# A change to a kernel

A Trainium2 kernel in raw Bass. Each change is traced through the code before it is run; then its result is given, and at the end why.

## The inputs

From the reference program:

~~~python
kernel_name = 'mk_adaln_attn_ffn_d2_seqx_r4_74af43'
~~~

The reference program's inputs, by name, type and shape:

~~~text
x: float32 [4, 512, 512]
fside_BxSxS_0: float32 [4, 512, 512]
cond_512: float32 [4, 128]
L0_cond_w: float32 [512]
L0_cond_u: float32 [512]
L0_attn_in_proj_w: float32 [2320, 512]
L0_attn_conv_w: float32 [1280, 4]
L0_attn_conv_b: float32 [1280]
L0_attn_dt_bias: float32 [16]
L0_attn_A_log: float32 [16]
L0_attn_D_skip: float32 [16]
L0_attn_norm_w: float32 [1024]
L0_attn_out_proj_w: float32 [512, 1024]
L0_cond2_w: float32 [512]
L0_cond2_u: float32 [512]
L0_ffn_gate_w: float32 [8, 512]
L0_ffn_gate_b: float32 [8]
L0_ffn_w1: float32 [8, 1024, 512]
L0_ffn_b1: float32 [8, 1024]
L0_ffn_w2: float32 [8, 512, 512]
L0_ffn_b2: float32 [8, 512]
L1_cond_w: float32 [512]
L1_cond_u: float32 [512]
L1_attn_w_q: float32 [512, 2048]
L1_attn_w_kv: float32 [512, 1024]
L1_attn_w_dense: float32 [2048, 512]
L1_cond2_w: float32 [512]
L1_cond2_u: float32 [512]
L1_ffn_gate_w: float32 [1408, 512]
L1_ffn_up_w: float32 [1408, 512]
L1_ffn_down_w: float32 [512, 1408]
L1_ffn_gate_s: float32 [1408]
L1_ffn_up_s: float32 [1408]
L1_ffn_down_s: float32 [512]
~~~

## The kernel

This version passes the check below. Parts that the changes do not touch are left out, as marked.

~~~python
from contextlib import ExitStack
import numpy as np
import concourse.bass as bass
from concourse import mybir
F32, F32R, BF16, I32 = mybir.dt.float32, mybir.dt.float32r, mybir.dt.bfloat16, mybir.dt.int32
ALU, ACT, AX = mybir.AluOpType, mybir.ActivationFunctionType, mybir.AxisListType
P = 128
BATCH, T, C = 4, 512, 512
KC = C // P
TB = T // P
N_GATES = 4
TILES = BATCH * KC
EXP30 = float(np.exp(np.float32(30.0)))
HEADS_M, HD, D_IN = 16, 64, 1024
XC = D_IN // P
N_CONV = XC + 2
IN_COLS = 2 * D_IN + 2 * P + HEADS_M
# ... lines 18 to 20 left out
E, I_MOE = 8, 512
M_PIECES, M_PIECE = 3, KC * I_MOE
MOE_W = M_PIECES * M_PIECE
TOKENS = BATCH * T
NT = TOKENS // P
NBLK = (2 * TOKENS + E * (P - 1)) // P
# ... lines 27 to 33 stand in the diff
GROUPS, HPG, DH = 4, 4, 128
SCALE = DH ** -0.5
NI = GROUPS * BATCH
A_K, A_V, A_Q = 0, C, 2 * C
# ... lines 38 to 40 left out
FS = 11
# ... lines 42 to 45 left out
for _name, _n in (("u", 16), ("w", 16), ("conv_w", 4 * N_CONV), ("conv_b", N_CONV), ("norm_w", XC), ("d_skip", XC),
                  ("gate_s", FS), ("up_s", FS), ("down_s", KC)):
# ... lines 48 to 51 left out
G_VEC = KC
G_MAMBA = 4
G_MOE = 1 + G_MAMBA * BATCH
MOE_BLOCKS = 6
G_ATT = G_MOE + NBLK // MOE_BLOCKS + 1
N_PAIRS = (N_GATES * TILES - G_VEC) // 2
LATE = 2
ATT = 3
# ... lines 60 to 63 left out
def network(nc, xT, fT, condT, cols_d, rows_d, w_in_d, w_out_d, moe_d, gw_d, bias_d, rc_d, att_d, ffn_d, outT):
    g_dram = nc.dram_tensor("gates", (N_GATES * TILES, P, T), F32, kind="Internal").ap()
# ... lines 66 to 70 left out
    with ctx:
        def sem(name):
            return ctx.enter_context(nc.semaphore(name))
        def sb(name, shape, dt=F32, stack=ctx):
            return stack.enter_context(nc.sbuf_tensor(name, shape, dt))
# ... lines 76 to 83 left out
        gw = sb("gw", [P, KC, E])
        ident = sb("ident", [P, P])
        ident_b = sb("ident_b", [P, P], BF16)
        ones = sb("ones", [P, P])
        sel_h = sb("sel_h", [P, HEADS_M], F32R)
        causal_b = sb("causal_b", [P, P], BF16)
# ... lines 90 to 97 left out
        bank = [ctx.enter_context(nc.psum_tensor(f"bank{i}", [P, 512], F32)) for i in range(8)]
        def col(name, i):
            return cols[:, COLS[name] + i:COLS[name] + i + 1]
        condT_s = sb("condT_s", [P, BATCH])
# ... lines 102 to 106 left out
        g_v = sb("g_v", [P, 4, T], F32, gs_)
        g_eu = sb("g_eu", [P, 2, T], F32, gs_)
        g_s = sb("g_s", [P, 2, 2, T], F32, gs_)
        with ExitStack() as s:
            w_out = sb("w_out", [P, XC, C], F32, s)
# ... lines 112 to 115 left out
            w_in = sb("w_in", [P, KC, IN_COLS], F32, s)
# ... lines 117 to 140 left out
        with ExitStack() as s:
            m_stage = sb("m_stage", [P, MOE_W], F32, s)
            mw = sb("mw", [P, 2, 2, MOE_W], F32R, s)
            ug = sb("ug", [P, 3, C], F32, s)
            bu_hi = sb("bu_hi", [P, KC, P], F32R, s)
            bu_lo = sb("bu_lo", [P, KC, P], F32R, s)
            m_t = sb("m_t", [P, I_MOE], F32, s)
            m_y = sb("m_y", [P, I_MOE], F32, s)
# ... lines 149 to 173 stand in the diff
                ut = sb("ut", [P, 4, C], F32, s2)
            with ExitStack() as s2:
                oh_r = sb("oh_r", [P, 2 * NT, P], BF16, s2)
                oh_j = sb("oh_j", [P, 2 * NT, NBLK], F32, s2)
                oh_v = sb("oh_v", [P, 2 * NT, 2, NBLK], BF16, s2)
        gs_.close()
        with ExitStack() as s:
# ... lines 181 to 208 left out
            with ExitStack() as s2:
# ... lines 210 to 214 left out
                f_u = sb("f_u", [P, T], F32, s2)
                f_y = sb("f_y", [P, T], F32, s2)
# ... lines 217 to 223 stand in the diff
        g_clamped, ob_read = sem("g_clamped"), sem("ob_read")
        g_exp, g_vec, g_pool, pre_in = sem("g_exp"), sem("g_vec"), sem("g_pool"), sem("pre_in")
# ... lines 226 to 228 left out
        dve_step = sem("dve_step")
# ... lines 230 to 238 left out
            sem("sq_done"), sem("ssq_done"), sem("rms_done"))
        out_done, x_added = sem("out_done"), sem("x_added")
# ... lines 241 to 251 stand in the diff
            sem("tu_done"), sem("bu_hi_ready"), sem("bu_split"), sem("g_done"), sem("l2_done"), sem("m_tanh"), sem("m_act"),
            sem("y_ready"), sem("ty_done"), sem("by_hi_ready"), sem("y_split"), sem("dn_done"), sem("out_copied"))
# ... lines 254 to 271 left out
        FIRST, FIRST_DMA = 1, 16
        PJ, R0, R1, EB, YD, YO, SM = bank[0:2], bank[2], bank[3], bank[4], bank[5], bank[6], bank[7]
        OB = (*PJ, R0, R1)
        XB = YD, YO
        RB = (R0, R1), PJ
# ... lines 277 to 283 stand in the diff
        FG, FU, FD = bank[0:2], bank[2:4], bank[4:8]
        S_AT = [(2, 256, 256), (2, 0, 256), (1, 0, 384), (0, 0, 512)]
        PR_AT = [0, 128, 384, 768]
        def tok(b):
            return bass.ds(b * T, T)
        def three(out, hi_w, lo_w, hi_x, lo_x, start, stop):
# ... lines 290 to 299 stand in the diff
            def inc(self, ins):
                ins.then_inc(self.s, 1)
                self.n += 1
# ... lines 303 to 307 left out
        T_GROUP = [(0, 512, 0), (1, 512, 512), (0, 256, 1024)]
        PT_AT = [(0, 512), (512, 384), (1024, 256), (896, 128)]
        N_MASKS = 10 + 5 + 4
        DVE_MAMBA = 67
# ... lines 312 to 328 left out
        def g_load(eng, k, s):
            eng.wait_ge(g_out[min(s, LATE)], g_uses(k, s) * 16 + FIRST_DMA)
            src = fT[bass.ds((k * 2 + G_VEC) % TILES, 2)].rearrange("o p t -> p o t")
# ... lines 332 to 387 left out
        def gate_inverse(eng, k, s, half=None):
# ... lines 389 to 445 left out
        def _(sp):
# ... lines 447 to 474 left out
            def fetch_gate(layer, b, dst, fetched):
# ... lines 476 to 481 left out
                for stored_, n in zip(g_out, counts):
                    sp.wait_ge(stored_, FIRST_DMA + 16 * n)
                src = g_dram[bass.ds(first, KC)].rearrange("k p t -> p k t")
                sp.dma_start(dst, src).then_inc(fetched, 16)
            with sp.Fori(0, BATCH - 1) as b:
# ... lines 487 to 508 stand in the diff
            def att_load(g, part):
                src = att_d[g] if isinstance(g, int) else att_d[bass.ds(g, 1)].rearrange("o p w -> (o p) w")
                o = slice(*PART[part])
                sp.dma_start(aw_in[:, o], src[:, o]).then_inc(a_staged[part], 16)
# ... lines 513 to 527 left out
            def ffn_stage(s, before, par):
                if before is not None:
                    sp.wait_ge(fw_split, FIRST + before)
                src = ffn_d[s] if isinstance(s, int) else ffn_d[bass.ds(s, 1)].rearrange("o p w -> (o p) w")
# ... lines 532 to 546 left out
        def _(pool):
            n = [0]
            def done(ins):
                ins.then_inc(masks_ready, 1)
                n[0] += 1
# ... lines 552 to 589 left out
            pool.wait_ge(setup_step, PRE_DENS)
            combine(r, d0, d1, ALU.mult).then_inc(pre_pool, 1)
            pool.wait_ge(setup_step, PRE_INVERSE)
# ... lines 593 to 599 left out
            with pool.Fori(0, G_MOE // 2) as two:
                for s in range(2):
# ... lines 602 to 608 stand in the diff
                nc.gpsimd.tensor_copy(idx_now[:, q:q + 1], idx[:, bass.ds(j, 1)])
                pool.drain()
                nc.gpsimd.indirect_dma_start(ug[:, q, :], None, u_dram, bass.IndirectOffsetOnAxis(
                    ap=idx_now[:, q:q + 1], axis=0)).then_inc(gathered[q], 16)
            pool.wait_ge(route_vec, IDX_READY)
            for i in range(4):
                pool.wait_ge(ut_stored[i], 16 * (NT // 4))
            for j in range(3):
                gather(j, j)
            with pool.Fori(0, NBLK // MOE_BLOCKS) as trip:
                k, s = moe_pair(trip)
                def ahead(i):
# ... lines 621 to 670 left out
        def _(act):
            for counted in (*y_stored,):
                act.sem_inc(counted, FIRST_DMA)
# ... lines 674 to 676 left out
            act.wait_ge(loaded, 64)
            A(dec0[:], cols[:, COLS["w"]:COLS["w"] + 16], ACT.Exp).then_inc(setup_act, 1)
# ... lines 679 to 685 stand in the diff
            act.wait_ge(setup_step, N_GATES)
            act.wait_ge(pre_in, 32)
            act.dma_start(w_in[:], w_in_d).then_inc(w_loaded, 16)
            act.dma_start(w_out[:], w_out_d).then_inc(pre_in, 16)
            for i in range(2):
                for t in range(2):
                    v, _, ek, eu = pre_tile(i, t)
                    A(ek, v, ACT.Exp).then_inc(setup_act, 1)
                    A(eu, v, ACT.Exp, bias=u_all[:, 2 * i + t:2 * i + t + 1]).then_inc(setup_act, 1)
            for t in range(2):
                gate((0, 0), t)
            act.wait_ge(masks_ready, N_MASKS)
            def tanh_x(k, b, dst, reused):
                if reused is not None:
                    act.wait_ge(u_ready, FIRST + reused)
                A(dst, XT[:, :, tok(b)], ACT.Tanh, scale=0.5).then_inc(x_tanh, 1)
            act.wait_ge(pre_in, 48)
            for j in range(XC):
                A(w_out[:, j, :], w_out[:, j, :], ACT.Copy, scale=col("norm_w", j)).then_inc(setup_act, 1)
# ... lines 705 to 708 left out
            with act.Fori(0, BATCH) as b:
# ... lines 710 to 715 left out
                def first_tap(q, ch):
# ... lines 717 to 719 left out
                    A(acc[q % 2], PJ[q % 2][:], ACT.Identity, bias=col("conv_b", ch),
                      scale=col("conv_w", 4 * ch + 3)).then_inc(tap0, 1)
# ... lines 722 to 778 left out
                A(rms_inv, SM[:], ACT.Sqrt, scale=1.0 / D_IN, bias=eps_c[:]).then_inc(rms_done, 1)
# ... lines 780 to 785 left out
            def last_sequence(m):
                act.wait_ge(x_added, KC * (BATCH - 1) + m + 1)
                A(tx_moe[:, m, :], XT[:, m, tok(BATCH - 1)], ACT.Tanh, scale=0.5).then_inc(last_tanh, 1)
# ... lines 789 to 793 left out
            for p in range(M_PIECES):
                o = slice(p * M_PIECE, (p + 1) * M_PIECE)
                act.dma_start(m_stage[:, o], moe_d[0][:, o]).then_inc(m_staged[p], 16)
# ... lines 797 to 803 stand in the diff
                    act.wait_ge(y_ready, j)
                A(m_t[:], UG[q][:], ACT.Tanh, scale=0.851).then_inc(m_tanh, 1)
# ... lines 806 to 811 stand in the diff
                    o = slice(p * M_PIECE, (p + 1) * M_PIECE)
                    act.wait_ge(masks_ready, N_MASKS)
                    dst = mw[:, slot, 0, o] if isinstance(slot, int) else mw[:, bass.ds(slot, 1), 0, o].rearrange("p o w -> p (o w)")
                    A(dst, m_stage[:, o], ACT.Copy).then_inc(mw_hi_ready, 1)
            def next_expert(j, last):
                def entry(row, at):
# ... lines 818 to 824 stand in the diff
                def inner_hi():
                    act.wait_ge(ty_done, j + 1)
# ... lines 827 to 847 stand in the diff
                    gate((k + 1, s), 1)
# ... lines 849 to 854 stand in the diff
                if (h, q) == (1, 0):
                    g_store(act, k, s)
                if (h, q) == (1, 1):
                    g_load(act, k + 1, s)
# ... lines 859 to 865 stand in the diff
            gate(moe_pair(0), 0)
# ... lines 867 to 881 stand in the diff
                else:
                    act.wait_ge(cb_done, TB * (b + 1))
                A(u_in[:, :, tok(b % BATCH)], XT[:, :, tok(b % BATCH)], ACT.Tanh, scale=0.5).then_inc(x_tanh, 1)
                if ffn:
                    input_hi(b, ffn)
            def input_hi(b, ffn=False):
                k = (3 if ffn else 2) * BATCH + b - 1 + IN_PARTS
                act.wait_ge(u_ready, FIRST + k + 1)
                act.wait_ge(masks_ready, N_MASKS)
                A(u_hi[:, :, tok(b % BATCH)], u_in[:, :, tok(b % BATCH)], ACT.Copy).then_inc(u_hi_ready, 1)
            def first_input():
                def tanh_part(c):
                    A(u_in[:, c, tok(0)], XT[:, c, tok(0)], ACT.Tanh, scale=0.5).then_inc(x_tanh, 1)
                def hi_part(c):
                    act.wait_ge(u_ready, FIRST + 2 * BATCH + c)
                    A(u_hi[:, c, tok(0)], u_in[:, c, tok(0)], ACT.Copy).then_inc(u_hi_ready, 1)
                act.wait_ge(cb_done, TB)
                act.wait_ge(masks_ready, N_MASKS)
# ... lines 900 to 928 left out
            def probs_exp(i, h):
# ... lines 930 to 932 left out
                for qb in range(TB):
                    bk, c0, _ = S_AT[qb]
                    w = (qb + 1) * P
                    A(probs[:, h % 2, PR_AT[qb]:PR_AT[qb] + w], S_[bk][:, c0:c0 + w], ACT.Exp,
                      bias=nmx[:, h % 2, qb:qb + 1], scale=SCALE,
# ... lines 938 to 957 left out
            def att_act(i, mod, u=None):
                first, last = mod == "first", mod == "last"
                half, k = (0, 1, 0, 1)[mod - 3] if u is not None else None, None
# ... lines 961 to 1053 left out
        def _(dve):
# ... lines 1055 to 1230 left out
            with dve.Fori(0, BATCH) as b:
# ... lines 1232 to 1262 left out
                def taps(q, ch):
                    dve.wait_ge(tap0, N_CONV * b + q + 1)
                    for k in range(1, 4):
                        if k > 1:
                            step.wait()
                        ins = V.scalar_tensor_tensor(acc[q % 2][:, k:T], PJ[q % 2][:, 0:T - k], col("conv_w", 4 * ch + 3 - k),
# ... lines 1269 to 1277 left out
                def weighted(ch):
                    dve.wait_ge(x_transposed, XC * b + ch + 1)
                    for dst, n, factor in ((state, TB - 1, dts), (xdt, TB, dt_t)):
                        out = dst[:, :, ch * P:(ch + 1) * P].rearrange("p a (h d) -> p a h d", h=2)
                        ins = V.tensor_tensor(out, by_token(XB[ch % 2][:], n, ch), of_heads(factor, n, ch), ALU.mult)
# ... lines 1283 to 1322 left out
                def state_sum(tb, half):
# ... lines 1324 to 1326 left out
                    if tb:
# ... lines 1328 to 1332 left out
                        ins = V.tensor_tensor(state[:, tb, o], state[:, tb, o], SB[tb][half][:], ALU.add)
# ... lines 1334 to 1400 left out
            route = Steps(dve, dve_step)
            route.base = DVE_MAMBA * BATCH
            def rconst(name, n, at=0):
                return rc[:, RC[name] + at:RC[name] + at + n]
            def each(ins):
                route.inc(ins)
                route.wait()
            token_copies(dve, 0)
            dve.wait_ge(g_fetched[BATCH - 1], 16)
            for m in range(KC):
                dve.wait_ge(last_tanh, m + 1)
                u = uf1[:, BATCH - 1, m, :]
                V.scalar_tensor_tensor(u, tx_moe[:, m, :], 1.0, u, ALU.add, ALU.mult).then_inc(last_u, 1)
# ... lines 1414 to 1423 stand in the diff
            each(V.tensor_tensor(lg[:], LGP[:, 0:NT * E].rearrange("p (a e) -> p a e", a=NT), gb, ALU.add))
            for a in range(NT):
                route.inc(V.max(mx8[:, a, :], lg[:, a, :]))
            route.wait()
# ... lines 1428 to 1430 left out
            V.tensor_tensor(lg[:], lg[:], mx8[:, :, 0:1].to_broadcast(wide), ALU.subtract).then_inc(route_vec, 1)
            rst = rconst("rst", NT * E)
# ... lines 1433 to 1436 left out
            each(V.tensor_tensor(pre[:], pre[:], r4[:, 0, :].unsqueeze(2).to_broadcast(wide), ALU.is_le))
            each(V.tensor_tensor(eq[:], eq[:], pre[:], ALU.mult))
            V.tensor_tensor(gt[:], gt[:], eq[:], ALU.add).then_inc(route_vec, 1)
# ... lines 1440 to 1446 stand in the diff
            route.inc(V.tensor_tensor(sel2[:], gt[:], sel1[:], ALU.subtract))
            each(V.reciprocal(r4[:, 1, :], r4[:, 0, :]))
            dve.wait_ge(route_mm, PREFIX_DONE)
            each(V.tensor_copy(excl[:].rearrange("p a e -> p (a e)").rearrange("p (e a) -> p e a", e=E),
                               LGP[:, 256:384].rearrange("p (a e) -> p e a", a=NT)))
            each(V.tensor_tensor_scan(incl[:].rearrange("p a e -> p (a e)"), rconst("rst2", NT * E),
                                      excl[:].rearrange("p a e -> p (a e)"), 0.0, ALU.mult, ALU.add))
# ... lines 1454 to 1476 left out
            dve.wait_ge(route_mm, U_DONE)
            for i in range(4):
                dve.wait_ge(ut_stored[i], 16 * (NT // 4))
            route.inc(V.tensor_tensor(oh_r[:], choices(2, P), rconst("iota", P).unsqueeze(1).to_broadcast([P, 2 * NT, P]),
                                      ALU.is_equal))
            assert route.n == AT_ROWS, route.n
            each(V.tensor_tensor(oh_j[:], choices(1, NBLK), rconst("iota", NBLK).unsqueeze(1).to_broadcast([P, 2 * NT, NBLK]),
                                 ALU.is_equal))
            route.inc(V.tensor_tensor(oh_v[:, :, 0, :], oh_j[:], rconst("blk", 2 * NT).unsqueeze(2).to_broadcast([P, 2 * NT, NBLK]),
                                      ALU.mult))
            V.tensor_scalar(oh_v[:, :, 1, :], oh_j[:], rconst("place", 1), None, ALU.mult).then_inc(route_vec, 1)
            each(V.tensor_tensor(ecmp[:], nb[:, 1, :].unsqueeze(1).to_broadcast([P, NBLK + 1, E]),
                                 rconst("iota", NBLK + 1).unsqueeze(2).to_broadcast([P, NBLK + 1, E]), ALU.is_le))
            each(V.tensor_reduce(etab[:, 0, :], ecmp[:], AX.X, ALU.add))
# ... lines 1491 to 1496 stand in the diff
            V.tensor_copy(idx[:], idx_f[:]).then_inc(route_vec, 1)
# ... lines 1498 to 1505 stand in the diff
            for k, sel in enumerate((sel1, sel2)):
                each(V.tensor_tensor(rtmp[:], sel[:], wx[:], ALU.mult))
                each(V.tensor_reduce(we[:, k, :], rtmp[:], AX.X, ALU.add))
            dve.wait_ge(route_vec, TAB_READY)
            def split_lo(e, slot, pieces=range(M_PIECES)):
                for p in pieces:
                    dve.wait_ge(mw_hi_ready, M_PIECES * e + p + 1)
                    o = slice(p * M_PIECE, (p + 1) * M_PIECE)
# ... lines 1514 to 1524 stand in the diff
            def inner(j, q):
                dve.wait_ge(l2_done, j + 1)
                dve.wait_ge(m_act, j + 1)
                V.scalar_tensor_tensor(m_y[:], UL[q][:], 1.0, m_t[:], ALU.add, ALU.mult).then_inc(y_ready, 1)
            def u_lo_split(j):
                dve.wait_ge(bu_hi_ready, j + 1)
                V.tensor_tensor(flat(bu_lo[:]), TP[:], flat(bu_hi[:]).bitcast(F32), ALU.subtract).then_inc(bu_split, 1)
# ... lines 1532 to 1538 stand in the diff
                    return tab[0:1, row, at:at + 1] if last else tab[0:1, row, bass.ds(at, 1)]
                return (dve.value_load(entry(2, j), min_val=0, max_val=1),
                        dve.value_load(entry(1, j + 1), min_val=1, max_val=E - 1))
            def block_dve(pair, h, q, nxt, last):
                j = pair * 6 + (3 * h + q)
                k, s = moe_pair(pair)
                def inner_lo():
                    dve.wait_ge(by_hi_ready, j + 1)
                    V.tensor_tensor(flat(by_lo[:]), TP[:], flat(by_hi[:]).bitcast(F32), ALU.subtract).then_inc(y_split, 1)
# ... lines 1548 to 1574 left out
                    clamp((k + 1, s), 0)
                    clamp((k + 1, s), 1)
# ... lines 1577 to 1584 stand in the diff
            glu(0, 0)
            inner(0, 0)
# ... lines 1587 to 1589 left out
            with dve.Fori(0, NBLK // 6) as pair:
                nxt = next_expert(pair * 6, False)
                for h in range(2):
                    for q in range(3):
                        nxt = block_dve(pair, h, q, nxt, False)
            nxt = next_expert(NBLK - 3, True)
            for q in range(3):
                nxt = block_dve(NBLK // 6, 0, q, nxt, True)
# ... lines 1598 to 1627 left out
            def row_max(i, h):
                dve.wait_ge(scores_done, HPG * i + h + 1)
                for qb in range(TB):
                    bk, c0, _ = S_AT[qb]
# ... lines 1632 to 1643 left out
            def pt_lo_split(i, h, groups):
                for r in groups:
                    bk, w, c0 = T_GROUP[r]
# ... lines 1647 to 1687 left out
            def att_dve(i, mod, u=None):
                first, last = mod == "first", mod == "last"
                g = None
                if u is not None:
                    half, pair = (mod - 3) % 2, (u * 2 + (G_ATT + (mod - 3) // 2), ATT)
# ... lines 1693 to 1827 left out
        def _(pe):
            for counted in (z_done, dn_done, c_done, f_down):
                pe.sem_inc(counted, FIRST)
# ... lines 1831 to 1837 stand in the diff
                pe.wait_ge(u_ready, FIRST + b + 1)
                for k in range(KC):
                    mm = M(EB[0:HEADS_M, :], w_in[:, k, DT_COL:IN_COLS], um[:, k, :], start=(k == 0), stop=(k == KC - 1))
# ... lines 1841 to 1959 left out
            for b in range(BATCH):
# ... lines 1961 to 1964 left out
                for tb in range(TB):
                    a, o = b * TB + tb, slice(tb * P, (tb + 1) * P)
                    if a >= 3:
                        keep_busy({3: 12, 7: 16}.get(a, 0))
                        pe.wait_ge(ut_copied[(a - 3) % 2], (a - 3) // 2 + 1)
# ... lines 1970 to 1972 left out
                    if a >= 3:
                        keep_busy(2)
                    for kc in range(KC):
# ... lines 1976 to 2013 stand in the diff
                    mm = transposed(TP[:, kc * P:(kc + 1) * P], ug[:, q, kc * P:(kc + 1) * P])
                mm.then_inc(tu_done, 1)
            def block_pe(it, q, last):
                j = it * 3 + q
                e0 = pe.value_load(tab[0:1, 0, j:j + 1] if last else tab[0:1, 0, bass.ds(j, 1)], min_val=0, max_val=E - 1)
# ... lines 2019 to 2026 left out
                    up_lin(j + 1, (q + 1) % 3, e1, e1 % 2)
                pe.wait_ge(y_split, j + 1)
# ... lines 2029 to 2038 stand in the diff
            pe.wait_ge(bu_split, 1)
            inputs_T(1, 1, 0)
            with pe.Fori(0, NBLK // 3 - 1) as it:
# ... lines 2042 to 2079 left out
            def scores(i, h):
# ... lines 2081 to 2084 left out
                for qb in range(TB - 1, -1, -1):
                    bk, c0, w = S_AT[qb]
# ... lines 2087 to 2238 left out
                    ffn_down(s, par, b)
            with pe.Fori(0, FS // 2) as it:
                ffn_pe(it * 2, 0, False)
# ... lines 2242 to 2255 stand in the diff
    chunks = lambda v: v.reshape(-1, P).T
    b1 = i["L0_ffn_b1"].reshape(E, I_MOE, 2)
    gates = ("L0_cond", "L0_cond2", "L1_cond", "L1_cond2")
# ... lines 2259 to 2264 left out
    row = np.concatenate([i["L0_attn_dt_bias"], i["L0_attn_A_log"], i["L0_ffn_gate_b"]])
    w1 = i["L0_ffn_w1"].reshape(E, I_MOE, 2, KC, P).transpose(0, 4, 2, 3, 1).reshape(E, P, 2 * M_PIECE)
    w2 = i["L0_ffn_w2"].reshape(E, C, I_MOE // P, P).transpose(0, 3, 2, 1).reshape(E, P, M_PIECE)
    wq = i["L1_attn_w_q"].reshape(KC, P, GROUPS, HPG, DH).transpose(2, 1, 3, 0, 4).reshape(GROUPS, P, -1)
    wkv = i["L1_attn_w_kv"].reshape(KC, P, 2, GROUPS, DH).transpose(2, 3, 1, 0, 4).reshape(2, GROUPS, P, -1)
    wd = i["L1_attn_w_dense"].reshape(GROUPS, HPG, DH, C).transpose(0, 2, 1, 3).reshape(GROUPS, P, -1)
    up = np.stack([i["L1_ffn_gate_w"], i["L1_ffn_up_w"]]).reshape(2, FS, P, KC, P).transpose(1, 4, 3, 0, 2).reshape(FS, P, -1)
    down = i["L1_ffn_down_w"].reshape(C, FS, P).transpose(1, 2, 0)
    out = dict(
        xT=i["x"].transpose(2, 0, 1).reshape(C, -1),
        fT=i["fside_BxSxS_0"].transpose(0, 2, 1).reshape(TILES, P, T),
        condT=i["cond_512"].T, cols=cols, rows=np.broadcast_to(row, (P, N_ROWS)),
# ... lines 2277 to 2283 stand in the diff
    out = nc.dram_tensor("outT", (C, BATCH * T), F32, kind="ExternalOutput").ap()
    network(nc, *aps, out)
# ... lines 2286 to 2293 left out
~~~

## The check

Each version is built for the chip and then run in the instruction-level simulator with its race detector on. The run must end, and the outputs must be finite and agree with the reference within bounds. A version can fail by a data race, a semaphore race, a deadlock, NaN or inf, wrong values, a read of memory that it has not written, or a refusal by the build. The simulator fills memory that was never written with NaN and refuses most reads of bytes that still belong to an earlier tile. The race detector takes semaphore waits and drains, with what follows from them, as order. Queue order serves between TensorE's matmuls and transposes, except in the row-tile case below; on another engine it does not order a compute instruction's write after an earlier compute instruction's read, whatever the distance. It also counts as data races, when nothing orders them, two engines on one PSUM bank and 32-partition quadrant, reads included; two matmuls from different row tiles of one tiling mode into one bank and quadrant; and two Pool instructions in which different Q7 cores both read or both write the same 16 partitions, the cores being counted from each operand's start partition. A wait on an engine's compute instruction covers its earlier compute instructions. Most reads of SBUF or PSUM bytes last written under another tensor's name are refused, padding included.

## Change 1, to the kernel above

~~~diff
--- before.py
+++ after.py
@@ -27,7 +27,7 @@
 ROUND = 1.5 * 2 ** 23
 RC = {}
 _at = 0
-for _name, _n in (("iota", P), ("before", P), ("rst", NT * E), ("rst2", NT * E), ("full", NT), ("blk", 2 * NT), ("place", 1), ("row", 1)):
+for _name, _n in (("iota", P), ("before", P), ("rst", NT * E), ("rst2", NT * E), ("full", NT), ("blk", 2 * NT), ("place", 1)):
     RC[_name] = _at
     _at += _n
 N_RC = _at
@@ -149,25 +149,22 @@
             by_hi = sb("by_hi", [P, KC, P], F32R, s)
             by_lo = sb("by_lo", [P, KC, P], F32R, s)
             m_o = sb("m_o", [P, 2, C], F32, s)
-            sb("pad_b", [P, 256], F32, s)
-            bias_r = sb("bias_r", [P, 2 * I_MOE + C], F32R, s)
-            sel_e = sb("sel_e", [P, 3, P], F32R, s)
-            row_e = sb("row_e", [P, 1], F32, s)
-            exp_of = sb("exp_of", [P, NBLK + 1], F32, s)
+            bias_u = sb("bias_u", [P, 3, 2 * I_MOE], F32, s)
             idx = sb("idx", [P, NBLK], I32, s)
             idx_now = sb("idx_now", [P, 3], I32, s)
-            tab = sb("tab", [P, 3, NBLK + 1], I32, s)
+            tab = sb("tab", [P, 4, NBLK + 1], I32, s)
+        bias_dn = g_v[:, 0:2, :]
         with ExitStack() as s:
             sb("pad_m", [P, 3, MOE_W], F32, s)
             uf1 = sb("uf1", [P, BATCH, KC, T], F32, s)
             rc = sb("rc", [P, N_RC], F32, s)
-            bias_f = sb("bias_f", [P, 2 * I_MOE + C], F32, s)
+            e_hi = sb("e_hi", [P, 2, NBLK + 1], F32, s)
             lg, ex, gt, eq, pre, wx, sel1, sel2, posm, incl, excl, rtmp = (sb(f"rt{i}", [P, NT, E], F32, s) for i in range(12))
             mx8 = sb("mx8", [P, NT, 8], F32, s)
             r4 = sb("r4", [P, 2, NT], F32, s)
             nb = sb("nb", [P, 3, E], F32, s)
             posf = sb("posf", [P, 3, 2, NT], F32, s)
-            etab = sb("etab", [P, 3, NBLK + 1], F32, s)
+            etab = sb("etab", [P, 4, NBLK + 1], F32, s)
             ecmp = sb("ecmp", [P, NBLK + 1, E], F32, s)
             idx_f = sb("idx_f", [P, NBLK], F32, s)
             with ExitStack() as s2:
@@ -217,7 +214,7 @@
                 sb("pad_f", [P, 2 * ATT_W - 2 * 2 * FFN_W - 7 * T], F32, s2)
                 f_stage = sb("f_stage", [P, 2, FFN_W], F32, s2)
         loaded, x_loaded, w_loaded = sem("loaded"), sem("x_loaded"), sem("w_loaded")
-        masks_ready, setup_step, setup_mm, setup_act = sem("masks_ready"), sem("setup_step"), sem("setup_mm"), sem("setup_act")
+        masks_ready, setup_step, setup_act = sem("masks_ready"), sem("setup_step"), sem("setup_act")
         pre_pool = sem("pre_pool")
         g_in = [sem(f"g_in{i}") for i in range(3)]
         g_out = [sem(f"g_out{i}") for i in range(3)]
@@ -241,11 +238,13 @@
         last_tanh, last_u, ut_T = sem("last_tanh"), sem("last_u"), sem("ut_T")
         ut_copied = [sem(f"ut_copied{i}") for i in range(2)]
         ut_stored = [sem(f"ut_stored{i}") for i in range(4)]
-        route_mm, route_vec, lg_exp = sem("route_mm"), sem("route_vec"), sem("lg_exp")
-        LGP_DONE, U_DONE, PREFIX_DONE, IDX_DONE = 1, 2, 3, 4
+        route_mm, route_vec = sem("route_mm"), sem("route_vec")
+        COND_DONE, LGP_DONE, U_DONE, PREFIX_DONE, BITS_SET, IDX_DONE = 1, 2, 3, 4, 5, 6
         LG_SUB, MASK_READY, ONEHOT_READY, IDX_READY, TAB_READY = 1, 2, 3, 4, 5
         m_staged = [sem(f"m_staged{i}") for i in range(M_PIECES)]
-        mw_hi_ready, w_split, sel_ready = sem("mw_hi_ready"), sem("w_split"), sem("sel_ready")
+        mw_hi_ready, w_split = sem("mw_hi_ready"), sem("w_split")
+        up_bias_in, dn_bias_in = sem("up_bias_in"), sem("dn_bias_in")
+        filled = sem("filled")
         gathered = [sem(f"gathered{i}") for i in range(3)]
         y_stored = [sem(f"y_stored{i}") for i in range(2)]
         tu_done, bu_hi_ready, bu_split, g_done, l2_done, m_tanh, m_act, y_ready, ty_done, by_hi_ready, y_split, dn_done, out_copied = (
@@ -277,7 +276,7 @@
         SB = (R0, R1), PJ, (YD, YO)
         BC = SM, EB
         UT, LGP, SPARE = bank[4:7], bank[7], bank[0]
-        AT_PREFIX, AT_POSITION, AT_ROWS = 38, 47, 51
+        AT_PREFIX, AT_POSITION, AT_ROWS = 35, 44, 48
         UG, UL, DN, TP = bank[0:3], bank[3:6], bank[6], bank[7]
         IN_PARTS = 3
         S_, TT_, PP = bank[0:3], bank[3:5], bank[5:8]
@@ -290,10 +289,12 @@
             nc.tensor.matmul(out, hi_w, hi_x, start=start, stop=False)
             nc.tensor.matmul(out, hi_w, lo_x, start=False, stop=False)
             return nc.tensor.matmul(out, lo_w, hi_x, start=False, stop=stop)
-        def keep_busy(n):
+        def keep_busy(n, into=SPARE):
+            mm = None
             for _ in range(n):
-                nc.tensor.matmul(SPARE[:].rearrange("p (a l) -> p a l", a=TB), ident_b[:],
-                                 causal_b[:].unsqueeze(1).to_broadcast([P, TB, P]), start=True, stop=True)
+                mm = nc.tensor.matmul(into[:].rearrange("p (a l) -> p a l", a=TB), ident_b[:],
+     causal_b[:].unsqueeze(1).to_broadcast([P, TB, P]), start=True, stop=True)
+            return mm
         class Steps:
             def __init__(self, eng, s):
                 self.eng, self.s, self.base, self.n = eng, s, 0, 0
@@ -487,22 +488,30 @@
                 gates(b, False)
             gates(BATCH - 1, True)
             sp.wait_ge(x_added, KC * BATCH)
-            sp.wait_ge(masks_ready, N_MASKS + 1)
             sp.dma_start(rc[:], rc_d).then_inc(loaded, 16)
-            for h in range(2):
-                sp.dma_start(bias_f[32 * h:32 * h + E, :], bias_d).then_inc(loaded, 16)
+            def up_bias(e):
+                sp.dma_start(bias_u[:, e % 3, :], bias_d[e][:, 0:2 * I_MOE]).then_inc(up_bias_in, 16)
+            def dn_bias(e):
+                sp.dma_start(bias_dn[:, e % 2, :], bias_d[e][:, 2 * I_MOE:]).then_inc(dn_bias_in, 16)
             def stage(e):
                 for p in range(M_PIECES):
-                    if not isinstance(e, int):
-                        sp.wait_ge(w_split, M_PIECES * (e - 1) + p + 1)
-                    src = moe_d[e] if isinstance(e, int) else moe_d[bass.ds(e, 1)].rearrange("o p w -> (o p) w")
+                    sp.wait_ge(w_split, M_PIECES * (e - 1) + p + 1)
                     o = slice(p * M_PIECE, (p + 1) * M_PIECE)
-                    sp.dma_start(m_stage[:, o], src[:, o]).then_inc(m_staged[p], 16)
+                    sp.dma_start(m_stage[:, o], moe_d[e][:, o]).then_inc(m_staged[p], 16)
+                    if p == 0:
+                        up_bias(e)
+                        if e > 1:
+                            dn_bias(e - 1)
+            up_bias(0)
             for a in range(NT):
                 sp.wait_ge(ut_copied[a % 2], a // 2 + 1)
                 sp.dma_start(u_dram[a * P:(a + 1) * P, :], ut[:, a % 4, :]).then_inc(ut_stored[a % 4], 16)
-            with sp.Fori(1, E) as e:
+            sp.wait_ge(g_out[0], FIRST_DMA + 16 * ((G_MOE + 1) // 2))
+            dn_bias(0)
+            for e in range(1, E):
                 stage(e)
+            sp.wait_ge(w_split, M_PIECES * (E - 1) + 1)
+            dn_bias(E - 1)
             sp.wait_ge(dn_done, FIRST + NBLK)
             for i in range(2):
                 sp.wait_ge(y_stored[i], FIRST_DMA + 16 * ((NBLK + 1 - i) // 2))
@@ -602,7 +611,6 @@
                     pair_gate(two * 2 + s, s)
             pair_gate(G_MOE - 1, (G_MOE - 1) % 2)
             pool.wait_ge(x_added, KC * BATCH)
-            done(nc.gpsimd.memset(bias_f[:], 0.0))
             def gather(j, q):
                 if not (isinstance(j, int) and j < 3):
                     pool.wait_ge(tu_done, j - 2)
@@ -679,7 +687,7 @@
             act.wait_ge(setup_act, 1)
             A(dec0[:], dec0[:], ACT.Exp, scale=-1.0).then_inc(setup_act, 1)
             A(a_neg[:], rows[:, HEADS_M:2 * HEADS_M], ACT.Exp).then_inc(setup_act, 1)
-            act.wait_ge(setup_mm, 1)
+            act.wait_ge(route_mm, COND_DONE)
             A(tf[:], bank[0][:, 0:BATCH], ACT.Tanh, scale=0.5).then_inc(setup_act, 1)
             def gate(pair, t):
                 gate_exps(act, *pair, t)
@@ -797,7 +805,7 @@
             for b in range(1, BATCH):
                 token_copies(act, b)
             act.wait_ge(route_vec, LG_SUB)
-            A(ex[:], lg[:], ACT.Exp).then_inc(lg_exp, 1)
+            A(ex[:], lg[:], ACT.Exp).then_inc(last_tanh, 1)
             def up_tanh(j, q):
                 act.wait_ge(g_done, j + 1)
                 if not (isinstance(j, int) and j == 0):
@@ -806,6 +814,23 @@
             def u_hi_copy(j):
                 act.wait_ge(tu_done, j + 1)
                 A(bu_hi[:].rearrange("p k t -> p (k t)"), TP[:], ACT.Copy).then_inc(bu_hi_ready, 1)
+            def fill_up(packed, q):
+                act.wait_ge(up_bias_in, packed % 8 * 16 + 16)
+                for t, half in ((UG, 0), (UL, 1)):
+                    o = slice(half * I_MOE, (half + 1) * I_MOE)
+                    if isinstance(packed, int):
+                        src = bias_u[:, packed // 8, o]
+                    else:
+                        src = bias_u[:, bass.ds(packed // 8, 1), o].rearrange("p o w -> p (o w)")
+                    A(t[q][:], src, ACT.Copy).then_inc(filled, 1)
+            def fill_dn(j, packed):
+                act.wait_ge(dn_bias_in, packed % 8 * 16 + 16)
+                act.wait_ge(out_copied, FIRST + j)
+                src = bias_dn[:, bass.ds(packed % 2, 1), :].rearrange("p o w -> p (o w)")
+                A(DN[:], src, ACT.Copy, scale=2.0).then_inc(filled, 1)
+            def packed_of(j, last):
+                at = tab[0:1, 3, j:j + 1] if last else tab[0:1, 3, bass.ds(j, 1)]
+                return act.value_load(at, min_val=0, max_val=8 * 2 + E - 1)
             def split_hi(e, slot, pieces=range(M_PIECES)):
                 for p in pieces:
                     act.wait_ge(m_staged[p], 16 * (e + 1))
@@ -818,7 +843,7 @@
                     return tab[0:1, row, at:at + 1] if last else tab[0:1, row, bass.ds(at, 1)]
                 return (act.value_load(entry(2, j), min_val=0, max_val=1),
                         act.value_load(entry(1, j + 1), min_val=1, max_val=E - 1))
-            def block_act(pair, h, q, nxt, last):
+            def block_act(pair, h, q, nxt, packed, last):
                 it = pair * 2 + h
                 j = it * 3 + q
                 k, s = moe_pair(pair)
@@ -827,21 +852,27 @@
                     A(by_hi[:].rearrange("p k t -> p (k t)"), TP[:], ACT.Copy).then_inc(by_hi_ready, 1)
                 if last and q == 2:
                     inner_hi()
+                    fill_dn(j, packed[0])
                 else:
                     flag, e = nxt
                     with act.If(flag != 0):
                         act.wait_ge(dn_done, FIRST + j)
                         split_hi(e, e % 2, (0,))
                         inner_hi()
+                        fill_dn(j, packed[0])
                         split_hi(e, e % 2, (1,))
                         up_tanh(j + 1, (q + 1) % 3)
+                        if not (last and q >= 1):
+                            fill_up(packed[2], (q + 2) % 3)
                         split_hi(e, e % 2, (2,))
                         if not (last and q >= 1):
                             u_hi_copy(j + 2)
                     with act.Else():
                         inner_hi()
+                        fill_dn(j, packed[0])
                         up_tanh(j + 1, (q + 1) % 3)
                         if not (last and q >= 1):
+                            fill_up(packed[2], (q + 2) % 3)
                             u_hi_copy(j + 2)
                 if (h, q) == (1, 2):
                     gate((k + 1, s), 0)
@@ -849,6 +880,7 @@
                 o = (3 * h + q) % 2
                 more = (q < 1) if last else (h, q) != (1, 2)
                 nxt = next_expert(j + 1, last) if more else None
+                ahead = [packed_of(j + 3, last)] if (q < 0 if last else (h, q) != (1, 2)) else []
                 act.wait_ge(dn_done, FIRST + j + 1)
                 act.wait_ge(y_stored[o], pair * 48 + (FIRST_DMA + 16 * ((3 * h + q) // 2)))
                 A(m_o[:, o, :], DN[:], ACT.Copy, scale=0.5).then_inc(out_copied, 1)
@@ -859,7 +891,9 @@
                 act.wait_ge(out_copied, FIRST + j + 1)
                 dst = y_dram[j * P:(j + 1) * P, :] if last else y_dram[bass.ds(j * P, P), :]
                 act.dma_start(dst, m_o[:, o, :]).then_inc(y_stored[o], 16)
-                return nxt
+                return nxt, packed[1:] + ahead
+            act.wait_ge(route_mm, BITS_SET)
+            fill_up(0, 0)
             split_hi(0, 0)
             act.wait_ge(route_vec, IDX_READY)
             act.wait_ge(route_vec, TAB_READY)
@@ -867,15 +901,18 @@
             gate(moe_pair(0), 1)
             u_hi_copy(0)
             up_tanh(0, 0)
+            fill_up(packed_of(1, True), 1)
             u_hi_copy(1)
             with act.Fori(0, NBLK // 6) as pair:
                 nxt = next_expert(pair * 6, False)
+                packed = [packed_of(pair * 6 + i, False) for i in range(3)]
                 for h in range(2):
                     for q in range(3):
-                        nxt = block_act(pair, h, q, nxt, False)
+                        nxt, packed = block_act(pair, h, q, nxt, packed, False)
             nxt = next_expert(NBLK - 3, True)
+            packed = [packed_of(NBLK - 3 + i, True) for i in range(3)]
             for q in range(3):
-                nxt = block_act(NBLK // 6, 0, q, nxt, True)
+                nxt, packed = block_act(NBLK // 6, 0, q, nxt, packed, True)
             def gated_input(b, ffn=False):
                 if ffn:
                     act.wait_ge(ax_acc, FIRST + KC * (NI - BATCH + b + 1))
@@ -1414,10 +1451,7 @@
             for b in range(1, BATCH):
                 token_copies(dve, b)
                 if b == 2:
-                    dve.wait_ge(loaded, 64 + 48)
-                    each(V.tensor_scalar(bias_f[:, 2 * I_MOE:], bias_f[:, 2 * I_MOE:], 2.0, None, ALU.mult))
-                    each(V.tensor_copy(bias_r[:], bias_f[:]))
-                    route.inc(V.tensor_tensor(bias_r[32:32 + E, :], bias_f[32:32 + E, :], bias_r[32:32 + E, :].bitcast(F32), ALU.subtract))
+                    dve.wait_ge(loaded, 64 + 16)
             wide = [P, NT, E]
             dve.wait_ge(route_mm, LGP_DONE)
             gb = rows[:, 2 * HEADS_M:2 * HEADS_M + E].unsqueeze(1).to_broadcast(wide)
@@ -1440,7 +1474,7 @@
             dve.wait_ge(route_vec, MASK_READY)
             route.inc(V.tensor_tensor_scan(pre[:].rearrange("p a e -> p (a e)"), rst, gt[:].rearrange("p a e -> p (a e)"), 0.0,
                                            ALU.mult, ALU.add))
-            dve.wait_ge(lg_exp, 1)
+            dve.wait_ge(last_tanh, KC + 1)
             each(V.tensor_tensor(wx[:], ex[:], gt[:], ALU.mult))
             route.inc(V.scalar_tensor_tensor(sel1[:], pre[:], 1.5, gt[:], ALU.is_lt, ALU.mult))
             each(V.tensor_reduce(r4[:, 0, :], wx[:], AX.X, ALU.add))
@@ -1491,6 +1525,10 @@
             route.inc(V.memset(etab[:, 1, 0:1], 0.0))
             route.inc(V.memset(etab[:, 2, NBLK:NBLK + 1], 0.0))
             each(V.tensor_scalar(etab[:, 0, :], etab[:, 0, :], E - 1.0, None, ALU.min))
+            route.inc(V.tensor_scalar(e_hi[:, 0, :], etab[:, 0, :], 2.5, -24.0, ALU.is_ge, ALU.mult))
+            each(V.tensor_scalar(e_hi[:, 1, :], etab[:, 0, :], 5.5, -24.0, ALU.is_ge, ALU.mult))
+            each(V.tensor_tensor(e_hi[:, 0, :], e_hi[:, 0, :], e_hi[:, 1, :], ALU.add))
+            route.inc(V.scalar_tensor_tensor(etab[:, 3, :], etab[:, 0, :], 9.0, e_hi[:, 0, :], ALU.mult, ALU.add))
             dve.wait_ge(route_mm, IDX_DONE)
             each(V.tensor_copy(idx_f[:], LGP[:, NBLK:2 * NBLK]))
             each(V.scalar_tensor_tensor(idx_f[:], LGP[:, 0:NBLK], float(P), idx_f[:], ALU.mult, ALU.add))
@@ -1498,8 +1536,6 @@
             dve.wait_ge(route_vec, IDX_READY)
             each(V.tensor_scalar(etab[:, 1, 1:NBLK + 1], etab[:, 0, 0:NBLK], 1.0, E - 1.0, ALU.add, ALU.min))
             each(V.tensor_tensor(etab[:, 2, 0:NBLK], etab[:, 1, 1:NBLK + 1], etab[:, 1, 0:NBLK], ALU.subtract))
-            route.inc(V.tensor_copy(exp_of[:], etab[:, 0, :]))
-            route.inc(V.tensor_copy(row_e[:], rconst("row", 1)))
             V.tensor_copy(tab[:], etab[:]).then_inc(route_vec, 1)
             route.inc(V.tensor_copy(pos_i[:], posf[:, 0]))
             each(V.tensor_tensor(wx[:], wx[:], r4[:, 1, :].unsqueeze(2).to_broadcast(wide), ALU.mult))
@@ -1514,11 +1550,6 @@
                     hi, lo = ((mw[:, slot, i, o] if isinstance(slot, int) else mw[:, bass.ds(slot, 1), i, o].rearrange("p o w -> p (o w)"))
                               for i in range(2))
                     V.tensor_tensor(lo, m_stage[:, o], hi.bitcast(F32), ALU.subtract).then_inc(w_split, 1)
-            def select(j, q):
-                if not (isinstance(j, int) and j < 3):
-                    dve.wait_ge(dn_done, FIRST + j - 2)
-                V.tensor_scalar(sel_e[:, q, :], row_e[:].to_broadcast([P, P]), exp_of[:, bass.ds(j, 1)], None,
-                                ALU.is_equal).then_inc(sel_ready, 1)
             def glu(j, q):
                 dve.wait_ge(m_tanh, j + 1)
                 V.scalar_tensor_tensor(m_t[:], m_t[:], 1.0, UG[q][:], ALU.add, ALU.mult).then_inc(m_act, 1)
@@ -1532,7 +1563,6 @@
             def next_inner(j, q, last):
                 inner(j + 1, (q + 1) % 3)
                 if not (last and q >= 1):
-                    select(j + 2, (q + 2) % 3)
                     u_lo_split(j + 2)
             def next_expert(j, last):
                 def entry(row, at):
@@ -1577,8 +1607,6 @@
                 more = (q < 1) if last else (h, q) != (1, 2)
                 return next_expert(j + 1, last) if more else None
             split_lo(0, 0, (0,))
-            select(0, 0)
-            select(1, 1)
             split_lo(0, 0, (1,))
             u_lo_split(0)
             split_lo(0, 0, (2,))
@@ -1831,7 +1859,7 @@
             M = nc.tensor.matmul
             pe.wait_ge(masks_ready, 3)
             pe.wait_ge(loaded, 64)
-            M(bank[0][:, 0:BATCH], ones[:], condT_s[:], start=True, stop=True).then_inc(setup_mm, 1)
+            M(bank[0][:, 0:BATCH], ones[:], condT_s[:], start=True, stop=True).then_inc(route_mm, 1)
             pe.wait_ge(masks_ready, N_MASKS)
             pe.wait_ge(w_loaded, 16)
             with pe.Fori(0, BATCH) as b:
@@ -1976,38 +2004,43 @@
                         mm = M(LGP[:, a * E:(a + 1) * E], uf1[:, b, kc, o], gw[:, kc, :], start=(kc == 0), stop=(kc == KC - 1))
             mm.then_inc(route_mm, 1)
             pe.wait_ge(x_added, KC * BATCH)
-            pe.wait_ge(loaded, 64 + 48)
+            pe.wait_ge(loaded, 64 + 16)
             keep_busy(10)
             pe.wait_ge(route_vec, MASK_READY)
             gt2 = gt[:].rearrange("p a e -> p (a e)")
             M(LGP[:, 128:256], rc[:, RC["before"]:RC["before"] + P], gt2, start=True, stop=True).then_inc(route_mm, 1)
             M(LGP[:, 256:384], ones[:], gt2, start=True, stop=True).then_inc(route_mm, 1)
-            for at in (AT_PREFIX, AT_POSITION, AT_ROWS):
+            for i in range(2):
+                pe.wait_ge(ut_copied[i], NT // 2)
+            pe.wait_ge(dve_step, DVE_MAMBA * BATCH + AT_PREFIX)
+            for into in (*UG, *UL, DN):
+                mm = keep_busy(1, into)
+            mm.then_inc(route_mm, 1)
+            for at in (AT_POSITION, AT_ROWS):
                 pe.wait_ge(dve_step, DVE_MAMBA * BATCH + at)
-                keep_busy(8)
+                keep_busy(8, UL[2])
             pe.wait_ge(route_vec, ONEHOT_READY)
             for c in range(2 * NT):
                 mm = M(LGP[:, 0:2 * NBLK], oh_r[:, c, :], oh_v[:, c].rearrange("p v j -> p (v j)"), start=(c == 0), stop=(c == 2 * NT - 1))
             mm.then_inc(route_mm, 1)
-            keep_busy(8)
-            def product(out, x_hi, x_lo, slot, c0, q, bias):
-                M(out, sel_e[:, q, :], bias_r[:, bias:bias + C], start=True, stop=False)
+            keep_busy(8, UL[2])
+            def product(out, x_hi, x_lo, slot, c0):
                 for kc in range(KC):
                     o = slice(c0 + kc * C, c0 + (kc + 1) * C)
                     hi, lo = ((mw[:, slot, i, o] if isinstance(slot, int) else mw[:, bass.ds(slot, 1), i, o].rearrange("p o w -> p (o w)"))
                               for i in range(2))
-                    M(out, x_hi[:, kc, :], hi, start=False, stop=False)
-                    M(out, x_hi[:, kc, :], lo, start=False, stop=False)
-                    mm = M(out, x_lo[:, kc, :], hi, start=False, stop=(kc == KC - 1))
+                    M(out, x_hi[:, kc, :], hi, start=False, stop=False, skip_group_check=True)
+                    M(out, x_hi[:, kc, :], lo, start=False, stop=False, skip_group_check=True)
+                    mm = M(out, x_lo[:, kc, :], hi, start=False, stop=(kc == KC - 1), skip_group_check=True)
                 return mm
             def up_glu(j, q, e, slot):
                 pe.wait_ge(bu_split, j + 1)
-                pe.wait_ge(sel_ready, j + 1)
+                pe.wait_ge(filled, 2 if isinstance(j, int) and j == 0 else j * 3 + 1)
                 pe.wait_ge(w_split, M_PIECES * e + 1)
-                product(UG[q][:], bu_hi, bu_lo, slot, 0, q, 0).then_inc(g_done, 1)
+                product(UG[q][:], bu_hi, bu_lo, slot, 0).then_inc(g_done, 1)
             def up_lin(j, q, e, slot):
                 pe.wait_ge(w_split, M_PIECES * e + 2)
-                product(UL[q][:], bu_hi, bu_lo, slot, M_PIECE, q, I_MOE).then_inc(l2_done, 1)
+                product(UL[q][:], bu_hi, bu_lo, slot, M_PIECE).then_inc(l2_done, 1)
             def inputs_T(j, q, it):
                 pe.wait_ge(gathered[q], 16 * (it + 1))
                 for kc in range(KC):
@@ -2029,10 +2062,10 @@
                 if not (last and q >= 1):
                     inputs_T(j + 2, (q + 2) % 3, it + (q + 2) // 3)
                 pe.wait_ge(w_split, M_PIECES * (e0 + 1))
-                pe.wait_ge(out_copied, FIRST + j)
-                product(DN[:], by_hi, by_lo, e0 % 2, 2 * M_PIECE, q, 2 * I_MOE).then_inc(dn_done, 1)
+                pe.wait_ge(filled, j * 3 + (3 if last and q == 2 else 5))
+                product(DN[:], by_hi, by_lo, e0 % 2, 2 * M_PIECE).then_inc(dn_done, 1)
             pe.wait_ge(route_vec, TAB_READY)
-            keep_busy(12)
+            keep_busy(12, UL[2])
             inputs_T(0, 0, 0)
             up_glu(0, 0, 0, 0)
             up_lin(0, 0, 0, 0)
@@ -2242,14 +2275,14 @@
                 ffn_pe(it * 2 + 1, 1, False)
             ffn_pe(FS - 1, 0, True)
 _SHAPES = dict(xT=(C, BATCH * T), fT=(TILES, P, T), condT=(P, BATCH), cols=(P, N_COLS), rows=(P, N_ROWS),
-               w_in=(P, KC, IN_COLS), w_out=(P, XC, C), moe=(E, P, MOE_W), gw=(P, KC, E), bias=(E, 2 * I_MOE + C), rc=(P, N_RC),
+               w_in=(P, KC, IN_COLS), w_out=(P, XC, C), moe=(E, P, MOE_W), gw=(P, KC, E), bias=(E, P, 2 * I_MOE + C), rc=(P, N_RC),
                att=(GROUPS, P, ATT_W), ffn=(FS, P, FFN_W))
 def routing_constants():
     one = np.ones((P, 1), np.float32)
     n = np.arange(P)
     parts = dict(iota=one * n, before=n[:, None] < n[None, :], rst=one * (np.arange(NT * E) % E > 0),
                  rst2=one * (np.arange(NT * E) % NT > 0), full=one * np.where(np.arange(NT) == 0, -1, P * np.arange(NT)),
-                 blk=one * (np.arange(2 * NT) % NT), place=n[:, None], row=n[:, None] % 32)
+                 blk=one * (np.arange(2 * NT) % NT), place=n[:, None])
     return np.concatenate([parts[k] for k in RC], axis=1).astype(np.float32)
 def lay_out(i):
     i = {k: np.asarray(v) for k, v in i.items()}
@@ -2277,7 +2310,7 @@
         w_in=i["L0_attn_in_proj_w"].T.reshape(KC, P, IN_COLS).transpose(1, 0, 2),
         w_out=i["L0_attn_out_proj_w"].T.reshape(XC, P, C).transpose(1, 0, 2),
         moe=np.concatenate([w1, w2], axis=2), gw=i["L0_ffn_gate_w"].T.reshape(KC, P, E).transpose(1, 0, 2),
-        bias=np.concatenate([b1[..., 0], b1[..., 1], i["L0_ffn_b2"]], axis=1), rc=routing_constants(), att=np.concatenate([wkv[0], wkv[1], wq, wd], axis=2), ffn=np.concatenate([up, down], axis=2))
+        bias=np.repeat(np.concatenate([b1[..., 0], b1[..., 1], i["L0_ffn_b2"]], axis=1)[:, None], P, axis=1), rc=routing_constants(), att=np.concatenate([wkv[0], wkv[1], wq, wd], axis=2), ffn=np.concatenate([up, down], axis=2))
     return {k: np.ascontiguousarray(v) for k, v in out.items()}
 def build(nc):
     aps = [nc.dram_tensor(f"in_{n}", s, F32, kind="ExternalInput").ap() for n, s in _SHAPES.items()]
~~~

### Trace

1. Hunks in order.
- RC loses "row".
- SBUF: `bias_r`, `sel_e`, `row_e`, `exp_of`, `bias_f` and the pad go. `bias_u` [P,3,1024], `bias_dn` (a view of `g_v` slots 0:2), `e_hi` and a fourth row in `etab`/`tab` arrive.
- Semaphores: `setup_mm` folds into `route_mm`, `lg_exp` into `last_tanh`, and `sel_ready` goes. `up_bias_in`, `dn_bias_in` and `filled` are new.
- AT_* drop by 3, and `keep_busy` takes a bank.
- SP: `up_bias`/`dn_bias` DMAs sit around the unrolled `stage`.
- Pool: the `bias_f` memset goes.
- ACT: `fill_up`, `fill_dn`, `packed_of`.
- DVE: bias and select steps go, packed indices come.
- PE: bits are set in banks 0 to 6, the bias matmul goes, and waits move to `filled`.
- Host: bias is repeated over P.

2. Does the `route_mm` numbering hold? The increments are the condition matmul 1, the mm closing the logits 2, "before" 3, ones 4, the last of the seven `keep_busy` matmuls 5, and the index product 6. These match COND_DONE to IDX_DONE. `last_tanh` takes KC from the tanhs and one from `ex`, all on ACT, so KC + 1 identifies the exp.

3. Step counts: the removed block held two `each` and one `route.inc`, three steps, all before AT_PREFIX. 38/47/51 become 35/44/48. The new `e_hi` steps follow AT_ROWS and shift nothing there.

4. Packed values: 9e - 24(e>=3) - 24(e>=6) gives 0, 9, 18, 3, 12, 21, 6, 15. Divided by 8 that is e%3, modulo 8 it is e, and modulo 2 it is e%2. The `value_load` bound 23 holds. Row 3 of `etab` is written over all NBLK+1 = 40 columns, and `each` steps come before the `tab` copy.

5. `filled`: fill_up(0,0) gives 2, the fill for block 1 gives 4, and block 0 gives 5 (down) and 7 (up for block 2).
- PE for down j=0 waits 5. Up j=1 waits 4 and up j=2 waits 7.
- Block 36 reaches 113 on its down fill, then 115. Block 37 gives 116 = 3*37+5. Block 38 gives 117 = 3*38+3.
- The list `packed` has three entries at (1,2), and in the tail it shrinks 3, 2, 1 with index 2 used only at q=0. The counts agree everywhere.

6. Do the start=False matmuls add to the ACT seed? The Trainium skill's page on PSUM says ACT writes leave the `has_written` bits alone and a matmul without first_mm adds where the bit is set. `keep_busy(1, into)` with start=True writes all 512 columns on 128 partitions of banks 0 to 6, so every bit is set. Later starts go to UL[2] (whole bank again) and to TP/LGP in bank 7. ACT waits BITS_SET before fill_up(0,0). Bank 5 is first filled in block 0 after `up_tanh(1)`, hence after g_done, behind the last `keep_busy(12, UL[2])`. The seed survives, and DN is seeded with 2b then copied at 0.5.

7. Bank reuse: `fill_up(packed[2], (q+2)%3)` in block j overwrites the banks of block j-1. `inner_hi` has waited ty_done j+1, which stands behind block j's inner and so behind DVE's reads of j-1. `fill_dn` waits out_copied FIRST + j, its own earlier copy.

8. SBUF overlap, in floats. The first stack has m_stage to 6144, mw to 30720, ug to 32256, bu to 33280, m_t/m_y to 34304, by to 35328, m_o to 36352, then `bias_u`. The second has pad to 18432, uf1 to 26624, small tensors to about 29696, and the `oh_*` set to about 34240. `bias_u` and `tab` lie beyond it. `ug` overlaps `oh_r`/`oh_j`, but gathers wait IDX_READY, after the index product read `oh_r` and DVE read `oh_j`. Total room cannot be formed from the printed lines.

9. Slot reuse: up_bias(3) overwrites slot 0 after w_split >= 7, which needs ACT's split_hi(2,(0,)) in a block of expert 1. Every fill for expert 0 stands earlier on ACT. dn_bias(2) overwrites slot 0 under the same wait. The data slots are safe. Whether `moe_pair` gates touch `g_v` 0:2 is decided in omitted lines.

10. What identifies a completed bias DMA? `fill_dn` waits `dn_bias_in, packed % 8 * 16 + 16`, so for expert 0 it waits 16. SP issues dn_bias(0) before the `for e in range(1, E)` loop and nothing waits for it there. dn_bias(1) is issued in stage(2), p=0, after `sp.wait_ge(w_split, M_PIECES * (e - 1) + p + 1)` = 4.
- w_split 4 comes from DVE's split of expert 1 piece 0, which needs mw_hi_ready 4.
- Block 0 has flag 1 (etab[1,0]=0, etab[1,1]=1), so ACT runs `split_hi(e, e % 2, (0,))` first and only afterwards `inner_hi()` and `fill_dn(j, packed[0])`.
- dn_bias(1) can therefore be in flight while ACT waits for 16, with dn_bias(0) possibly unfinished.

11. Does anything order dn_bias(0) before dn_bias(1)? The waits between them on SP are w_split 1, 2, 3 and 4, none of which depends on dn_bias_in. Both come from the SP queue, but the Trainium skill's DMA page states that completion is not FIFO per issuing engine, and that two DMAs in flight on one semaphore can fill each other's count. Partial increments of both can make 16 before either has landed.

12. Same question for `up_bias_in`. up_bias(1) is issued after w_split 1, itself behind ACT's wait for 16, so pair 0/1 is ordered. up_bias(2) is issued after w_split 4. That needs m_staged[0] at 32, whose DMA was issued before up_bias(1) and says nothing of it. If block 1 is expert 0, no wait for 32 need have run yet. `fill_up` then first asks for 32 behind ACT's wait for `m_staged[1]` at 32, whose weight DMA is issued after up_bias(1), so a second instance is not shown.

13. By contrast, m_staged[p] is one semaphore per piece, each reissued only after the split that consumed it, and ut_stored has four. Those do not share a pending count.

14. Weighing: values, counts, banks and slots hold. The wait on `dn_bias_in` can be met by increments of different DMAs, and that case exists on every input because block 0 always splits expert 1 first. In simulated timing dn_bias(0) probably lands long before, so values would come out right; the race detector is expected to report the semaphore race first.

Verdict before the run: it fails with a semaphore race (chance of passing: 22 in 100).

### Result

The version failed with a semaphore race.

~~~text
SemaphoreRace: SP (I-320) increments semaphore 180:dn_bias_in from 32 to 48 and is not ordered after Activation (I-2575)'s wait for it >= 32, which can be met by SP (I-312) (incremented it to 32) and also by this update: on hardware the wait may pass after either.
~~~

## Trying a fix

Steps 10 and 11 found this fault on dn_bias_in, one pair earlier: I-312 is dn_bias(1), I-320 is dn_bias(2), and Activation's wait is expert 1's 32. SP needs to wait for each predecessor's count before issuing. Step 12's up_bias_in gets the same wait.

~~~diff
--- before.py
+++ after.py
@@ -491,6 +491,10 @@
             sp.dma_start(rc[:], rc_d).then_inc(loaded, 16)
             def up_bias(e):
+                if e:
+                    sp.wait_ge(up_bias_in, 16 * e)
                 sp.dma_start(bias_u[:, e % 3, :], bias_d[e][:, 0:2 * I_MOE]).then_inc(up_bias_in, 16)
             def dn_bias(e):
+                if e:
+                    sp.wait_ge(dn_bias_in, 16 * e)
                 sp.dma_start(bias_dn[:, e % 2, :], bias_d[e][:, 2 * I_MOE:]).then_inc(dn_bias_in, 16)
             def stage(e):
~~~

Each bias DMA from the second on is issued after all 16 * e earlier increments, so a wait for a lower count is ordered behind what it counted and cannot be met by a later DMA. Counts and space stay as they were. The awaited DMAs are already issued and depend on nothing later, so no cycle arises. The risk left is a hidden fault, likely in g_v reuse or the SBUF layout, which rests on omitted lines. Chance of passing: 80 in 100.

The patched version passed the check.

The run confirms that the patched version passes; it was not run on a chip. The `dn_bias_in` waits cure the fault. The `up_bias_in` hunk was not tested alone, and its wait for 16 repeats an order that `w_split` 1 already gives before `up_bias(1)`. Given up is the overlap of consecutive bias DMAs on one semaphore, and later weight pieces on SP can be held behind these waits.

## Why change 1 failed

The deciding rule: an increment that a wait did not count, but by which the wait can also be met, must be ordered after that wait or after the increments that it counted. The Trainium skill's DMA page gives the physical reason: a DMA's 16 counts come from engines that finish independently.

Before the change the two `bias_f` loads came ahead of the expert loop, and their readers waited for the full `loaded` total of 64 + 48.

On a chip `fill_dn` could seed DN from a partly loaded `bias_dn` slot, so harm is possible (not run).

The trace in hindsight. The verdict before the run was right, and steps 10 and 11 named the rule that decided it: one semaphore, several bias DMAs, and no wait on its count between them. They followed the pair around the wait for 16, and the message reports the next pair.

Step 11 passed over one link for its own pair. `w_split` 4 needs `m_staged[0]` at 32, and the weight DMA that brings it there is issued after `dn_bias(0)`. The Trainium skill's DMA page says that an engine's semaphore increment lands after every earlier write from that engine. If both 128-partition transfers use all 16 engines, as that page gives, the full count of the weight DMA also covers `dn_bias(0)`, so step 11's claim that nothing orders the first pair is doubtful. The reported pair has no such link: `w_split` 7 needs `m_staged[0]` at 48, and that weight DMA is issued before `dn_bias(1)`.

Step 14's claim that the case on `dn_bias_in` "exists on every input" rests on that doubtful pair and on where DVE calls its split in block 0, which stands in left-out lines. The result does not show that pair.

Step 12 looked for a second instance on `up_bias_in`. The failing run does not report one, and the patched version has a wait on that count as well.

The pass of the patched version supports steps 5, 6, 7 and 9 only as far as the simulator sees. The recounted totals 113, 115, 116 and 117 hold.

To carry over. When several DMAs increment one semaphore and a consumer waits for a cumulative multiple of 16, check that each DMA that the wait does not count is ordered after the full increments that it does count, or after the consumer's own wait. DMAs that the wait counts together need no order among themselves. Sharing a queue does not provide this.
